# A change to a kernel

A Trainium2 kernel in raw Bass. Each change is traced through the code before it is run; then its result is given, and at the end why.

## The inputs

The reference program's inputs, by name, type and shape:

~~~text
L0_attn_X: float32 [2, 1024, 256]
L0_attn_ln_g: float32 [256]
L0_attn_ln_b: float32 [256]
L0_attn_Wq: float32 [256, 256]
L0_attn_bq: float32 [256]
L0_attn_Wk: float32 [256, 256]
L0_attn_bk: float32 [256]
L0_attn_Wv: float32 [256, 256]
L0_attn_bv: float32 [256]
L0_attn_Wo: float32 [256, 256]
L0_attn_bo: float32 [256]
L0_ffn_U: float32 [8, 256, 64]
L0_ffn_V: float32 [8, 64, 256]
L0_ffn_W1: float32 [256, 256]
L0_ffn_b1: float32 [256]
L0_ffn_W2: float32 [256, 8]
L0_ffn_b2: float32 [8]
~~~

## The kernel

This version passes the check below. Parts that the changes do not touch are left out, as marked.

~~~python
from contextlib import ExitStack
import concourse.bass as bass
from concourse import mybir
ALU = mybir.AluOpType
ACT = mybir.ActivationFunctionType
AX = mybir.AxisListType
F32 = mybir.dt.float32
BF16 = mybir.dt.bfloat16
F32R = mybir.dt.float32r
I32 = mybir.dt.int32
P = 128
HEADS = 16
DH = 16
HPG = 4
VW = 32
CHUNK = 512
TPC = CHUNK // P
LN_EPS = 1e-5
MASKED = -1e30
FLT_MAX = 3.4028235e38
RSQRT_MAGIC = float(0x5F3759DF)
DVE_RING, ACT_RING = 4, 3
STACKS = 4
PROBS = 3
TERMS, PARTS = 6, 3
ROWS = TERMS * DH
RES = 3
def max_units(tiles):
    units = []
    for t in range(tiles):
        for k0 in range(0, (t + 1) * P, CHUNK):
            w = min(CHUNK, (t + 1) * P - k0)
            n = 4 if w == P else 2 if w == 2 * P else 1
            units += [(t, k0, w, tuple(range(j, j + n)), k0 + w == (t + 1) * P) for j in range(0, HPG, n)]
    return units
def on_vector(g, unit):
    return g >= 2 and unit[4] and len(unit[3]) == 1
def block_units(tiles, g, c):
    mine = [u for u, unit in enumerate(max_units(tiles)) if unit[0] // TPC == c]
    if g == c == 0:
        mine.sort(key=lambda u: max_units(tiles)[u][3][-1] >= HPG // 2)
    return mine
def score_steps(tiles):
    return [(c, kt, max(kt * P, c * CHUNK), kt == TPC * (c + 1) - 1)
            for c in range(tiles // TPC) for kt in range(TPC * (c + 1))]
# ... lines 46 to 56 left out
    order, issued, due = [], 0, []
# ... lines 58 to 71 left out
    def target(k):
        for (k0, n0), (k1, n1) in zip(course, course[1:]):
            if k < k1:
                return n0 + (n1 - n0) * (k - k0) / (k1 - k0)
        return len(todo)
    issue_max(course[0][1])
    opening, order = order, []
# ... lines 79 to 99 left out
    for ev in order:
# ... lines 101 to 105 left out
        if pending and (ev[0] == "qk" or age > 3):
            out.append(pending)
            pending = None
        if ev[0] == "qk":
            pending, age = ("part", *ev[1:]), 0
    return out
def woven(*lists):
    at = sorted(((i + 0.5) / len(l), n, i) for n, l in enumerate(lists) for i in range(len(l)))
    return [lists[n][i] for _, n, i in at]
def program_order(batches, groups, tiles, parts):
    C = tiles // TPC
    ks, pairs = range(parts), range(0, tiles, 2)
    def chunk_tiles(c):
        return range(c * TPC, (c + 1) * TPC)
    def begin(b, c):
        return ([("xt", b, c, k) for k in ks] + [("qk", b, m, c, w) for m in ks for w in range(2)]
                + [("stack", b, 0, c)])
    def residual(b, c):
        return [("ot", b, c, k) for k in ks] + [
            ("r1", b, t) for t in pairs if t in chunk_tiles(c)] + [("ln2", b, c * TPC, TPC)]
    def mixture(b, c):
        return ([("x1t", b, c, k) for k in ks], [("h", b, c, k) for k in ks] + [("lg", b, c), ("weigh", b, c)])
    def maps(b, c):
        ts = chunk_tiles(c)
        o = [[("vx", b, t)] * (t in ts) + [("avt", b, t - 1)] * (t - 1 in ts) + [("u", b, t - 2)] * (t - 2 in ts)
             for t in range(ts[0], ts[-1] + 3)]
        return [e for part in o for e in part]
    half = len(pairs) // 2
    vs = [[("v", b, t) for t in pairs] for b in range(batches)]
    third = [[("ln3", b, c * TPC, TPC) for c in range(C)] for b in range(batches)]
    order = ([("load", 0)] + [("ln1", 0, c * TPC, TPC) for c in range(C)] + begin(0, 0) + [("stack", 0, 1, 0)]
             + begin(0, 1)[:parts] + vs[0][:2])
    for b in range(batches):
        nb = b + 1
        res = [residual(b, c) for c in range(C)]
        mix = [mixture(b, c) for c in range(C)]
        m = [maps(b, c) for c in range(C)]
        beside = {35: res[0][:parts], 36: res[0][parts:parts + 1], 37: res[0][parts + 1:-1], 38: res[0][-1:], 40: mix[0][0],
                  41: mix[0][1][:parts], 42: mix[0][1][parts:], 43: [("alpha", b, 0)] + m[0][:1], 44: m[0][1:2],
                  45: m[0][2:4], 46: m[0][4:5] + m[0][6:7], 47: m[0][5:6], 48: m[0][7:8]}
        if nb == batches:
            beside[47] = beside[47 + 1] = []
        if nb < batches:
            beside[30] = [("early", nb)]
            beside[41] = beside[41] + [("ln1", nb, 0, TPC)]
            beside[49] = [("xt", nb, 0, k) for k in ks]
            beside[43] += [("ln1", nb, TPC, TPC)]
        if b == 0:
            beside[9] = [("fold", 0)]
            for i, (name, k) in enumerate((name, k) for name in ("1", "vt") for k in ks):
                beside[24 + i] = beside.get(24 + i, []) + [("halve", 0, name, k)]
# ... lines 157 to 160 left out
            beside[k] = [("stack", b, g, c)] + beside.get(k, [])
        opening, rest = attention_order(b, groups, tiles, beside)
        qks = begin(b, 1)[parts:]
        if b == 0:
            at_split = opening.index(("split", 0, 0, 0))
            order += qks + woven(opening[:at_split], vs[0][2:3]) + [opening[at_split]] + vs[0][3:] + opening[at_split + 1:]
        else:
            order += qks[:3] + woven(qks[3:-1], before[:5], opening[:5]) + qks[-1:]
            order += woven(before[5:], opening[5:], vs[b][:1]) + third[b - 1][1:] + vs[b][1:]
        order += rest
        turned, mixed = mix[1]
        ot, (r4, r6, n) = res[1][:parts], res[1][parts:]
        if nb < batches:
            first, second = begin(nb, 0), begin(nb, 1)
            before = m[1]
            qk, (here, xt, later) = first[parts:-1], (first[-1:], second[:parts], [("stack", nb, 1, 0)])
            order += qk[:1] + ot + m[0][8:10] + [r4, r6, n] + qk[1:2] + m[0][10:11] + qk[2:3] + [("load", nb)] + turned
            order += qk[3:] + here + later + xt + mixed[:-2] + m[0][11:] + mixed[-2:] + third[b][:1] + [("alpha", b, 1)]
        else:
            order += m[0][5:6] + ot + m[0][7:8] + [r4, r6, n] + m[0][8:11] + turned + m[0][11:] + mixed
            order += [("alpha", b, 1)] + m[1][:2] + third[b][:1] + m[1][2:7] + [("ln3", b, TPC, 1)] + m[1][7:9] + [("ln3", b, TPC + 1, 1)]
            order += m[1][9:] + [("ln3", b, TPC + 2, 2)]
    return order
def block_kernel(nc, x, vecs, rows, wq, wk, wv, wo, w1, w2, vt, ut, out):
    NB, S, D = x.shape
    T = S // P
    C = S // CHUNK
    KC = D // P
    E = w2.shape[1]
    ER = vt.shape[1]
    RC = ER // P
    G = HEADS // HPG
    units, steps = max_units(T), score_steps(T)
    U, ST = len(units), len(steps)
    order = with_parts(program_order(NB, G, T, KC))
    quick = [ev for ev in order if ev == ("ln1", 0, 0, TPC) or ev[0] == "ln2"
             or ev[0] == "ln3" and ev[1] == NB - 1]
    x_v = x.rearrange("b (t p) d -> b p t d", p=P)
    out_v = out.rearrange("b (t p) d -> b p t d", p=P)
    with ExitStack() as ctx:
        def sb(name, shape, dt=F32):
            return ctx.enter_context(nc.sbuf_tensor(name, shape, dt))
        def sem(name):
            return ctx.enter_context(nc.semaphore(name))
# ... lines 205 to 207 left out
        w_1 = sb("w_1", [P, 2, KC, D], F32R)
        w_2 = sb("w_2", [P, KC, E])
        v_t = sb("v_t", [P, 2, KC, ER], F32R)
        u_t = sb("u_t", [P, RC, D])
        cols = sb("cols", [P, 5, KC])
        flat = sb("flat", [P, 2 * D + E])
        bv = sb("bv", [P, KC])
        ident = sb("ident", [P, P])
# ... lines 216 to 218 left out
        x_in = sb("x_in", [P, T, D])
        x1 = sb("x1", [P, T, D])
# ... lines 221 to 229 left out
        mres = sb("mres", [P, HPG, TPC])
        mhl = sb("mhl", [P, 2, PARTS, HPG, TPC], BF16)
        mrow = sb("mrow", [PARTS * HPG * TPC, 2, P], BF16)
        av_raw = sb("av_raw", [P, 2, CHUNK])
        rs = sb("rs", [P, TPC, HPG])
        st6 = sb("st6", [P, T, 6])
        mv = sb("mv", [P, T, 2])
        nv = sb("nv", [P, 4, TPC])
        rstd = sb("rstd", [P, T])
        eps = sb("eps", [P, 1])
        root = sb("root", [P, len(quick), 2, TPC])
        lg = sb("lg", [P, C, TPC, E])
        le = sb("le", [P, C, TPC, E])
        sm = sb("sm", [P, C, TPC])
        alpha = sb("alpha", [P, C, TPC, E])
        o_t = h_t = sb("o_t", [P, KC, CHUNK])
        x1_t = sb("x1_t", [P, 2, KC, CHUNK], F32R)
        avx = sb("avx", [P, 2, ER])
        avt = sb("avt", [P, 2, ER])
        o_sb = y = x1
# ... lines 250 to 253 left out
        xt = pr[2][:].rearrange("p (c k) s -> p c k s", c=C)
        ps = ctx.enter_context(nc.psum_tensor("ps", [P, 8, CHUNK], F32))
        values_bank = ps[:, DVE_RING + ACT_RING, :]
# ... lines 257 to 259 left out
        s_w = {n: sem(f"s_w_{n}") for n in ("qk", "v", "o", "1", "2", "vt", "ut")}
# ... lines 261 to 263 left out
        s_mask = sem("s_mask")
        s_one_minus = sem("s_one_minus")
        s_minus = sem("s_minus")
        s_ones = sem("s_ones")
        s_bo = sem("s_bo")
        s_dve = sem("s_dve")
        s_eps = sem("s_eps")
        s_variance = sem("s_variance")
        s_log = sem("s_log")
        s_root = sem("s_root")
        s_xh = sem("s_xh")
        s_act_full = sem("s_act_full")
        s_act_free = sem("s_act_free")
        s_dve_full = sem("s_dve_full")
        s_dve_free = sem("s_dve_free")
        s_weight_near = sem("s_weight_near")
        s_weight_far = sem("s_weight_far")
        s_near = sem("s_near")
        s_high = sem("s_high")
        s_mid = sem("s_mid")
# ... lines 284 to 288 left out
        s_value = sem("s_value")
        s_drain = sem("s_drain")
        s_x1 = sem("s_x1_done")
        s_logits = sem("s_logits")
        s_weighed = sem("s_weighed")
        s_y = sem("s_y")
        s_out = sem("s_out")
        def count(*kinds):
            return {ev: n + 1 for n, ev in enumerate(e for e in order if e[0] in kinds)}
        n_act = count("xt", "v", "score", "rows", "ot", "h", "avt")
        n_dve = count("qk", "fold", "max", "turn", "r1", "lg", "x1t", "vx", "u")
        n_near, n_halve, n_far = count("x1t"), count("halve"), count("far")
        n_high, n_part = count("qk"), count("part")
        n_weigh = count("weigh")
        n_variance = count("ln1", "r1", "u")
        n_root = {ev: n + 1 for n, ev in enumerate(quick)}
        def normalised(kind):
            done = [e for e in order if e[0] == kind]
            return {ev: sum(e[3] for e in done[:n + 1]) for n, ev in enumerate(done)}
        n_ln1, n_ln2, n_ln3 = normalised("ln1"), normalised("ln2"), normalised("ln3")
        n_logits = count("lg")
        n_split, n_rows = count("split"), count("rows")
        n_value, n_drain = count("value"), count("drain")
        on_diagonal = [s for s, (c, kt, q0, _) in enumerate(steps) if q0 == kt * P]
        n_causal = {ev: n + 1 for n, ev in enumerate(e for e in order if e[0] == "value" and e[3] in on_diagonal)}
        LOADS = 16 * 6
        first_unit, first_of_half = set(), {}
        for g in range(G):
            for c in range(C):
                mine = block_units(T, g, c)
                first_unit.add((g, mine[0]))
                for h in range(2):
                    u = next(u for u in mine if any(j // 2 == h for j in units[u][3]))
                    first_of_half.setdefault((g, u), []).append(h)
        def act_bank(ev):
            return ps[:, DVE_RING + (n_act[ev] - 1) % ACT_RING, :]
        def dve_bank(ev):
            return ps[:, (n_dve[ev] - 1) % DVE_RING, :]
        def probs(b, g, s):
            return pr[(n_value["value", b, g, s] - 1) % PROBS]
        def xh(b, c):
            return early_xh[c] if b else pr[0][:, 2 * c:2 * c + 2].rearrange("p h (t d) -> p (h t) d", d=D)
        def stored(b):
            return sum(ev[1] < b for ev in n_ln3)
        def part(w, c, n):
            return parts(w, c)[:, n]
        def parts(w, c):
            return qk_raw[:, w, c].bitcast(BF16).rearrange("p (n m s) -> p n m s", n=PARTS, m=KC)
        def stack_of(b, g):
            return (b * G + g) % STACKS
        def last_step(c):
            return [s for s in range(ST) if steps[s][0] == c][-1]
        def span(c):
            return slice(c * CHUNK, (c + 1) * CHUNK)
        def tile(t):
            return slice(t * P, (t + 1) * P)
        block = ctx.enter_context(nc.Block())
        @block.sync
        def _(sp):
            def weight(dst, src, name):
                sp.dma_start(dst, src.rearrange("(k p) n -> p k n", p=P)).then_inc(s_w[name], 16)
            for ev in order:
                kind, b = ev[:2]
# ... lines 352 to 409 left out
        def _(pool):
# ... lines 411 to 428 left out
            for ev in order:
# ... lines 430 to 442 left out
                if kind == "value" and ev in n_causal:
                    _, _, g, s = ev
                    q0 = steps[s][2]
                    blk = probs(b, g, s)[:, :, q0 % CHUNK:q0 % CHUNK + P]
                    pool.wait_ge(s_act_free, n_act["score", b, g, s, HPG - 1])
                    pool.affine_select(out=blk, in_=blk, compare_op=ALU.is_ge, fill=0.0, base=0,
                                       pattern=[[0, HPG], [1, P]], channel_multiplier=-1).then_inc(s_causal, 1)
        @block.scalar
        def _(act):
            nc.scalar.preload_act_table_set("natural_log_exp_and_others")
            act.wait_ge(s_one_minus, 1)
            def constant_rows(i):
                nc.scalar.activation(stk[i][ROWS:ROWS + PARTS].rearrange("p c h s -> p (c h s)").bitcast(F32),
                                     minus[ROWS:ROWS + PARTS, :].bitcast(F32).to_broadcast([PARTS, C * HPG * CHUNK // 2]),
                                     ACT.Copy).then_inc(s_minus, 1)
            constant_rows(0)
            for ev in order:
                kind, b = ev[:2]
                if ev in n_root:
                    first, second = root[:, n_root[ev] - 1, 0, :ev[3]], root[:, n_root[ev] - 1, 1, :ev[3]]
                    before = {"ln1": ev, "ln2": ("r1", b, ev[2] + ev[3] - 2), "ln3": ("u", b, ev[2] + ev[3] - 1)}[kind]
                    act.wait_ge(s_eps, 1)
                    act.wait_ge(s_variance, n_variance[before])
                    nc.scalar.activation(first, mv[:, ev[2]:ev[2] + ev[3], 1], ACT.Ln, bias=eps[:, 0:1]).then_inc(s_log, 1)
                    act.wait_ge(s_log, n_root[ev])
                    nc.scalar.activation(second, first, ACT.Exp, scale=-0.5).then_inc(s_root, 1)
                    if ev == quick[0]:
                        constant_rows(1)
                        act.wait_ge(s_cols, 16)
                if kind == "v" and b == 0 and ev[2] in (0, 2):
                    constant_rows(2 + ev[2] // 2)
                if kind == "halve":
                    _, _, name, k = ev
                    whole, split = split_weights[name]
                    act.wait_ge(s_w[name], 16)
                    nc.scalar.activation(split[:, 0, k], whole[:, k], ACT.Copy).then_inc(s_weight_near, 1)
                if kind == "x1t":
                    _, _, c, k = ev
                    act.wait_ge(s_dve_full, n_dve[ev])
                    nc.scalar.activation(x1_t[:, 0, k, :], dve_bank(ev), ACT.Copy).then_inc(s_near, 1)
                if kind in ("xt", "ot", "h"):
                    _, _, c, k = ev
                    act.wait_ge(s_act_full, n_act[ev])
                    if kind == "xt":
                        ins = nc.scalar.activation(xt[:, c, k, :], act_bank(ev), ACT.Identity,
# ... lines 488 to 490 left out
                    else:
                        ins = nc.scalar.activation(o_t[:, k, :], act_bank(ev), ACT.Copy)
                    ins.then_inc(s_act_free, 1)
                if kind == "rows":
                    _, _, g, c = ev
# ... lines 496 to 502 left out
                if kind == "v":
                    t = ev[2]
                    act.wait_ge(s_act_full, n_act[ev])
                    nc.scalar.activation(va[:, t:t + 2, :, 0:DH], act_bank(ev).rearrange("p (t h d) -> p t h d", t=2, h=HEADS),
                                         ACT.Copy).then_inc(s_act_free, 1)
                if kind == "qk":
                    _, _, m, c, w = ev
                    act.wait_ge(s_dve_full, n_dve[ev])
                    nc.scalar.activation(part(w, c, 0)[:, m], dve_bank(ev),
                                         ACT.Identity, bias=cols[:, 2 + w, m:m + 1]).then_inc(s_high, 1)
                if kind == "part":
                    _, _, m, c, w = ev
                    act.wait_ge(s_dve_free, n_dve["qk", b, m, c, w])
                    nc.scalar.activation(part(w, c, 1)[:, m], res[:, n_part[ev] % RES], ACT.Copy).then_inc(s_mid, 1)
                if kind == "score":
                    _, _, g, s, j = ev
                    c, kt, q0, _ = steps[s]
                    n = n_value["value", b, g, s]
                    if j == 0 and n > PROBS:
                        act.wait_ge(s_value, n - PROBS)
                    act.wait_ge(s_act_full, n_act[ev])
                    nc.scalar.activation(probs(b, g, s)[:, j, q0 - c * CHUNK:], act_bank(ev)[:, q0 - c * CHUNK:],
                                         ACT.Exp, scale=DH ** -0.5).then_inc(s_act_free, 1)
                if kind == "drain":
                    _, _, g, c = ev
                    act.wait_ge(s_value, n_value["value", b, g, last_step(c)])
                    n = n_drain[ev]
                    if n > 2:
                        before = [e for e in order if e[0] == "drain"][n - 3]
                        act.wait_ge(s_dve_full, n_dve["turn", *before[1:]])
                    nc.scalar.activation(av_raw[:, n % 2, :], values_bank, ACT.Copy).then_inc(s_drain, 1)
                if kind == "weigh":
                    c = ev[2]
                    act.wait_ge(s_logits, n_logits["lg", b, c])
                    nc.scalar.activation(le[:, c], lg[:, c], ACT.Exp).then_inc(s_weighed, 1)
                if kind == "avt":
                    t = ev[2]
                    act.wait_ge(s_act_full, n_act[ev])
                    if t >= 2:
                        act.wait_ge(s_dve_full, n_dve["u", b, t - 2])
                    nc.scalar.activation(avt[:, t % 2, :], act_bank(ev), ACT.Copy).then_inc(s_act_free, 1)
        @block.vector
        def _(dve):
            done = [0]
            def link(ins):
                done[0] += 1
                ins.then_inc(s_dve, 1)
                dve.wait_ge(s_dve, done[0])
            def refine_rstd(ts, ev):
                first = root[:, n_root[ev] - 1, 1, :len(ts)]
                v, t, i = (nv[:, n, :len(ts)] for n in range(3))
                span_ = slice(ts[0], ts[-1] + 1)
                link(nc.vector.tensor_scalar(v, mv[:, span_, 1], LN_EPS, None, ALU.add))
                dve.wait_ge(s_root, n_root[ev])
                link(nc.vector.tensor_tensor(t, first, first, ALU.mult))
                link(nc.vector.scalar_tensor_tensor(i, t, -0.5, v, ALU.mult, ALU.mult))
                link(nc.vector.scalar_tensor_tensor(rstd[:, span_], i, 1.5, first, ALU.add, ALU.mult))
            def make_rstd(ts):
                v, i, yy, t = (nv[:, n, :len(ts)] for n in range(4))
                span_ = slice(ts[0], ts[-1] + 1)
                link(nc.vector.tensor_scalar(v, mv[:, span_, 1], LN_EPS, None, ALU.add))
                link(nc.vector.tensor_scalar(i.bitcast(I32), v.bitcast(I32), 1, None, ALU.logical_shift_right))
                link(nc.vector.tensor_scalar(yy.bitcast(I32), i.bitcast(I32), -1.0, RSQRT_MAGIC, ALU.mult, ALU.add))
                for step in range(3):
                    link(nc.vector.tensor_tensor(t, yy, yy, ALU.mult))
                    link(nc.vector.scalar_tensor_tensor(i, t, -0.5, v, ALU.mult, ALU.mult))
                    dst = rstd[:, span_] if step == 2 else yy
                    link(nc.vector.scalar_tensor_tensor(dst, i, 1.5, yy, ALU.add, ALU.mult))
            def statistics(ts, src, ev):
                for t in ts:
                    if kind == "ln1" and b == 0 and t % 2 == 0:
                        dve.wait_ge(s_x[t // 2], 16)
                    ins = nc.vector.bn_stats(st6[:, t, :], src[:, t - ts[0], :])
                link(ins)
                for t in ts:
                    ins = nc.vector.bn_aggr(mv[:, t, :], st6[:, t, :])
                ins.then_inc(s_variance, 1)
                dve.wait_ge(s_variance, n_variance[ev])
            def normalise(ts, dst, src, sem_, ev):
                if ev in n_root:
                    refine_rstd(ts, ev)
                else:
                    make_rstd(ts)
                for t in ts:
                    nc.vector.tensor_scalar(dst[:, t - ts[0], :], src[:, t - ts[0], :], mv[:, t, 0:1], rstd[:, t:t + 1],
                                            ALU.subtract, ALU.mult).then_inc(sem_, 1)
            dve.wait_ge(s_mask, 6)
            for ev in order:
                kind, b = ev[:2]
                if kind == "ln1":
                    _, _, t, n = ev
                    if b:
                        dve.wait_ge(s_early, 16 * C * b)
                    c = t // TPC
                    src = early_x[c] if b else x_in[:, t:t + n]
                    statistics(range(t, t + n), src, ev)
                    normalise(range(t, t + n), xh(b, c), src, s_xh, ev)
                if kind == "qk":
# ... lines 601 to 607 left out
                    nc.vector.scalar_tensor_tensor(
                        res[:, n_high[ev] % RES], dve_bank(ev), cols[:, 2 + w, m:m + 1],
                        part(w, c, 0)[:, m], ALU.add, ALU.subtract).then_inc(s_dve_free, 1)
                if kind == "far":
                    _, _, name, k = ev
                    whole, split = split_weights[name]
                    dve.wait_ge(s_weight_near, n_halve["halve", *ev[1:]])
                    nc.vector.tensor_tensor(split[:, 1, k], whole[:, k], split[:, 0, k].bitcast(F32),
                                            ALU.subtract).then_inc(s_weight_far, 1)
                if kind == "x1t":
                    _, _, c, k = ev
                    dve.wait_ge(s_near, n_near[ev])
                    nc.vector.tensor_tensor(x1_t[:, 1, k, :], dve_bank(ev), x1_t[:, 0, k, :].bitcast(F32),
                                            ALU.subtract).then_inc(s_dve_free, 1)
                if kind == "fold":
                    dve.wait_ge(s_flat, 16)
                    dve.wait_ge(s_dve_full, n_dve[ev])
                    nc.vector.tensor_tensor(flat[:, D:2 * D], dve_bank(ev)[:, 0:D], flat[:, D:2 * D], ALU.add).then_inc(s_dve_free, 1)
                if kind == "max":
                    _, _, g, u = ev
                    t, k0, w, heads, _ = units[u]
                    dve.wait_ge(s_dve_full, n_dve[ev])
                    if (g, u) in first_unit and b * G + g >= 2:
                        dve.wait_ge(s_split, n_split["split", *divmod(b * G + g - 2, G), t // TPC])
                    dst = mx[:, g % 2, t // TPC, k0 // CHUNK, heads[0]:heads[-1] + 1, t % TPC]
                    if on_vector(g, units[u]):
                        nc.vector.tensor_tensor_reduce(dve_bank(ev)[:, 0:w], dve_bank(ev)[:, 0:w], causal[:, CHUNK - w:], 1.0, -FLT_MAX,
                                                       ALU.add, ALU.max, dst).then_inc(s_dve_free, 1)
                    else:
                        src = dve_bank(ev)[:, 0:len(heads) * w].rearrange("p (h k) -> p h k", k=w)
                        nc.vector.tensor_reduce(dst, src, AX.X, ALU.max).then_inc(s_dve_free, 1)
                    last_max = n_dve[ev]
                if kind == "split":
                    _, _, g, c = ev
                    dve.wait_ge(s_dve_free, last_max)
                    whole = mx[:, g % 2, c, 0]
                    if c:
                        link(nc.vector.tensor_tensor(whole, mx[:, g % 2, c, 0], mx[:, g % 2, c, 1], ALU.max))
                    if b * G + g:
                        dve.wait_ge(s_act_full, n_act["rows", *divmod(b * G + g - 1, G), c])
                    link(nc.vector.tensor_copy(mhl[:, c, 0], whole))
                    link(nc.vector.tensor_tensor(mres[:], whole, mhl[:, c, 0], ALU.subtract))
                    link(nc.vector.tensor_copy(mhl[:, c, 1], mres[:]))
                    nc.vector.tensor_tensor(mhl[:, c, 2], mres[:], mhl[:, c, 1], ALU.subtract).then_inc(s_split, 1)
                if kind == "turn":
                    _, _, g, c = ev
                    dve.wait_ge(s_dve_full, n_dve[ev])
                    if b and g == 0 and c == 0:
                        dve.wait_ge(s_out, 16 * stored(b))
                    o4 = dve_bank(ev).rearrange("p (t h v) -> p t h v", t=TPC, h=HPG)
                    link(nc.vector.reciprocal(rs[:], o4[:, :, :, DH]))
                    nc.vector.tensor_tensor(
                        o_sb[:, c * TPC:(c + 1) * TPC, g * HPG * DH:(g + 1) * HPG * DH].rearrange(
                            "p t (h d) -> p t h d", h=HPG),
                        o4[:, :, :, 0:DH], rs[:].unsqueeze(3).to_broadcast([P, TPC, HPG, DH]),
                        ALU.mult).then_inc(s_dve_free, 1)
                if kind == "r1":
                    t = ev[2]
                    dve.wait_ge(s_dve_full, n_dve[ev])
                    dve.wait_ge(s_bo, b * T + t + 2)
                    nc.vector.tensor_tensor(x_in[:, t:t + 2, :], dve_bank(ev).rearrange("p (t d) -> p t d", t=2),
                                            x_in[:, t:t + 2, :], ALU.add).then_inc(s_dve_free, 1)
                    dve.wait_ge(s_dve_free, n_dve[ev])
                    statistics((t, t + 1), x_in[:, t:t + 2], ev)
                if kind == "ln2":
                    normalise(range(ev[2], ev[2] + ev[3]), x1[:, ev[2]:ev[2] + ev[3]], x_in[:, ev[2]:ev[2] + ev[3]], s_x1, ev)
                if kind == "lg":
                    c = ev[2]
                    dve.wait_ge(s_dve_full, n_dve[ev])
                    b2 = flat[:, 2 * D:].unsqueeze(1).to_broadcast([P, TPC, E])
                    nc.vector.tensor_tensor(lg[:, c], dve_bank(ev)[:, 0:TPC * E].rearrange("p (t e) -> p t e", t=TPC), b2,
                                            ALU.add).then_inc(s_dve_free, 1)
                    dve.wait_ge(s_dve_free, n_dve[ev])
                    link(nc.vector.tensor_reduce(sm[:, c], lg[:, c], AX.X, ALU.max))
                    nc.vector.tensor_tensor(lg[:, c], lg[:, c], sm[:, c].unsqueeze(2).to_broadcast([P, TPC, E]),
                                            ALU.subtract).then_inc(s_logits, 1)
                if kind == "alpha":
                    c = ev[2]
                    dve.wait_ge(s_weighed, n_weigh["weigh", b, c])
                    link(nc.vector.tensor_reduce(sm[:, c], le[:, c], AX.X, ALU.add))
                    link(nc.vector.reciprocal(sm[:, c], sm[:, c]))
# ... lines 689 to 709 left out
        def _(pe):
            def take_act(ev):
                if n_act[ev] > ACT_RING:
                    pe.wait_ge(s_act_free, n_act[ev] - ACT_RING)
                return act_bank(ev)
            def take_dve(ev):
                if n_dve[ev] > DVE_RING:
                    pe.wait_ge(s_dve_free, n_dve[ev] - DVE_RING)
                return dve_bank(ev)
            def weights(name, b, n=16):
                if b == 0:
                    pe.wait_ge(s_w[name], n)
            def turn(bank, src, k, sem_=None, done=0):
                for i in range(TPC):
                    if sem_ is not None:
                        pe.wait_ge(sem_, done - TPC + 1 + i)
                    last = nc.tensor.transpose(bank[:, tile(i)], src[:, i, tile(k)], ident[:])
                return last
            def product(out_, lhs, rhs, n, copied=None):
                for k in range(n):
                    if copied:
                        pe.wait_ge(s_act_free, n_act[copied(k)])
                    last = nc.tensor.matmul(out_, lhs(k), rhs(k), start=(k == 0), stop=(k == n - 1))
                return last
            def part_products(out_, lhs, rhs, which, n, start=False, stop=False):
                terms = [(i, j, k) for i, j in which for k in range(n)]
                for i, j, k in terms:
                    last = nc.tensor.matmul(out_, lhs(i, k), rhs(j, k), start=start and (i, j, k) == terms[0],
                                            stop=stop and (i, j, k) == terms[-1])
                return last
            def turn_over(bank, n):
                for _ in range(n):
                    nc.tensor.matmul(bank, ident_b[:], ident_b[:].unsqueeze(1).to_broadcast([P, TPC, P]),
                                     start=True, stop=True)
# ... lines 744 to 746 left out
            for ev in order:
# ... lines 748 to 759 left out
                        by_tile = s_x1, n_ln2["ln2", b, c * TPC, TPC]
                        src = x1[:, c * TPC:(c + 1) * TPC]
                    turn(bank, src, k, *(by_tile if k == 0 else ())).then_inc(s_dve_full if kind == "x1t" else s_act_full, 1)
# ... lines 763 to 799 left out
                if kind == "rows":
                    _, _, g, c = ev
                    pe.wait_ge(s_split, n_split["split", b, g, c])
                    nc.tensor.matmul(take_act(ev)[0:PARTS * HPG * TPC, 0:P], mhl[:, c].rearrange("p a h t -> p (a h t)"),
                                     ident_b[:], start=True, stop=True).then_inc(s_act_full, 1)
                if kind == "score":
                    _, _, g, s, j = ev
                    c, kt, q0, _ = steps[s]
                    bank = take_act(ev)
                    if kt == 0 and j == 0:
                        if c and g < 2:
                            turn_over(bank, 6 if g else 13)
                        if b == c == 0:
                            pe.wait_ge(s_minus, g + 1)
                        pe.wait_ge(s_rows[c], 16 * (b * G + g + 1))
                    nc.tensor.matmul(bank[:, q0 - c * CHUNK:], stk[stack_of(b, g)][0:ROWS + PARTS, kt // TPC, j, tile(kt % TPC)],
                                     stq[stack_of(b, g)][0:ROWS + PARTS, c, j, q0 - c * CHUNK:],
                                     start=True, stop=True).then_inc(s_act_full, 1)
                if kind == "value":
                    _, _, g, s = ev
                    c, kt, q0, ends = steps[s]
                    if ev in n_causal:
                        pe.wait_ge(s_causal, n_causal[ev])
                    else:
                        pe.wait_ge(s_act_free, n_act["score", b, g, s, HPG - 1])
                    if n_value[ev] == 1:
                        pe.wait_ge(s_ones, 1)
                    if g == 0:
                        pe.wait_ge(s_act_free, n_act["v", b, kt // 2 * 2])
                    if kt == 0:
                        if n_drain["drain", b, g, c] > 1:
                            pe.wait_ge(s_drain, n_drain["drain", b, g, c] - 1)
                    for j in range(HPG):
                        last = nc.tensor.matmul(values_bank[j * VW:(j + 1) * VW, q0 - c * CHUNK:],
                                                va_rows[:, kt, (g * HPG + j) * (DH + 1):(g * HPG + j) * (DH + 1) + VW], probs(b, g, s)[:, j, q0 - c * CHUNK:],
                                                start=(kt == 0), stop=ends)
                    last.then_inc(s_value, 1)
                if kind == "turn":
                    _, _, g, c = ev
                    n = n_drain["drain", b, g, c]
                    pe.wait_ge(s_drain, n)
                    bank = take_dve(ev)
                    for i in range(TPC):
                        last = nc.tensor.transpose(bank[:, tile(i)], av_raw[:, n % 2, tile(i)], ident[:])
                    last.then_inc(s_dve_full, 1)
                if kind == "r1":
                    t = ev[2]
                    bank = take_dve(ev)
                    weights("o", b)
                    for i in range(2):
                        last = product(bank[:, i * D:(i + 1) * D], lambda k: o_t[:, k, tile((t + i) % TPC)], lambda k: w_o[:, k, :], KC,
                                       lambda k: ("ot", b, t // TPC, k))
                    last.then_inc(s_dve_full, 1)
                if kind == "h":
                    _, _, c, m = ev
                    bank = take_act(ev)
                    if b == 0:
                        pe.wait_ge(s_weight_far, n_far["far", 0, "1", KC - 1])
                    sides = lambda i, k: w_1[:, i, k, tile(m)], lambda j, k: x1_t[:, j, k, :]
                    pe.wait_ge(s_near, n_near["x1t", b, c, KC - 1])
                    part_products(bank, *sides, ((0, 0), (1, 0)), KC, start=True)
                    pe.wait_ge(s_dve_free, n_dve["x1t", b, c, KC - 1])
                    part_products(bank, *sides, ((0, 1),), KC, stop=True).then_inc(s_act_full, 1)
                if kind == "lg":
                    c = ev[2]
                    bank = take_dve(ev)
                    weights("2", b)
                    pe.wait_ge(s_act_free, n_act["h", b, c, KC - 1])
                    for i in range(TPC):
                        last = product(bank[:, i * E:(i + 1) * E], lambda k: h_t[:, k, tile(i)],
                                       lambda k: w_2[:, k, :], KC)
                    last.then_inc(s_dve_full, 1)
                if kind == "vx":
                    t = ev[2]
                    bank = take_dve(ev)
                    if b == 0:
                        pe.wait_ge(s_weight_far, n_far["far", 0, "vt", KC - 1])
                    part_products(bank, lambda i, k: x1_t[:, i, k, tile(t % TPC)], lambda j, k: v_t[:, j, k, :],
                                  ((0, 0), (0, 1), (1, 0)), KC, start=True, stop=True).then_inc(s_dve_full, 1)
# ... lines 879 to 891 left out
def kernel(**inputs):
# ... lines 893 to 897 left out
    D = x.shape[-1]
    n = D // P
    def by_pairs(v):
        return v.reshape(-1, HEADS // HPG, 2, n, DH).transpose(0, 3, 1, 2, 4).reshape(v.shape)
    def by_partition(v):
        return v.reshape(n, P).T
    vecs = np.concatenate([by_partition(v) for v in (
        a["L0_attn_ln_g"], a["L0_attn_ln_b"], by_pairs(a["L0_attn_bq"]), by_pairs(a["L0_attn_bk"]), a["L0_ffn_b1"])], axis=1)
    rows = np.concatenate([a["L0_attn_bv"], a["L0_attn_bo"], a["L0_ffn_b2"]])
    ins = {
        "x": x, "vecs": vecs, "rows": rows,
        "wq": by_pairs(a["L0_attn_Wq"]), "wk": by_pairs(a["L0_attn_Wk"]), "wv": a["L0_attn_Wv"], "wo": a["L0_attn_Wo"],
        "w1": a["L0_ffn_W1"], "w2": a["L0_ffn_W2"],
        "vt": a["L0_ffn_V"].transpose(2, 0, 1).reshape(D, -1),
        "ut": a["L0_ffn_U"].transpose(0, 2, 1).reshape(-1, D),
# ... lines 913 to 915 left out
    for name, v in ins.items():
        v = np.ascontiguousarray(v)
        arrays[f"in_{name}"] = v
        args.append(nc.dram_tensor(f"in_{name}", v.shape, mybir.dt.from_np(v.dtype), kind="ExternalInput").ap())
    out = nc.dram_tensor("out_y", x.shape, mybir.dt.from_np(x.dtype), kind="ExternalOutput").ap()
# ... lines 921 to 924 left out
~~~

## The check

Each version is built for the chip and then run in the instruction-level simulator with its race detector on. The run must end, and the outputs must be finite and agree with the reference within bounds. A version can fail by a data race, a semaphore race, a deadlock, NaN or inf, wrong values, a read of memory that it has not written, or a refusal by the build. The simulator fills memory that was never written with NaN and refuses most reads of bytes that still belong to an earlier tile. The race detector takes semaphore waits and drains, with what follows from them, as order. Queue order serves between TensorE's matmuls and transposes, except in the row-tile case below; on another engine it does not order a compute instruction's write after an earlier compute instruction's read, whatever the distance. It also counts as data races, when nothing orders them, two engines on one PSUM bank and 32-partition quadrant, reads included; two matmuls from different row tiles of one tiling mode into one bank and quadrant; and two Pool instructions in which different Q7 cores both read or both write the same 16 partitions, the cores being counted from each operand's start partition. A wait on an engine's compute instruction covers its earlier compute instructions. Most reads of SBUF or PSUM bytes last written under another tensor's name are refused, padding included.

## Change 1, to the kernel above

~~~diff
--- before.py
+++ after.py
@@ -112,6 +112,10 @@
 def woven(*lists):
     at = sorted(((i + 0.5) / len(l), n, i) for n, l in enumerate(lists) for i in range(len(l)))
     return [lists[n][i] for _, n, i in at]
+def drained_twice(b, rest, g):
+    rest = [ev for ev in rest if ev not in (("drain", b, g, 1), ("turn", b, g, 1))]
+    drain2, turn2 = ([(kind, b, p) for p in range(2)] for kind in ("drain2", "turn2"))
+    return rest + drain2, turn2
 def program_order(batches, groups, tiles, parts):
     C = tiles // TPC
     ks, pairs = range(parts), range(0, tiles, 2)
@@ -143,8 +147,6 @@
         beside = {35: res[0][:parts], 36: res[0][parts:parts + 1], 37: res[0][parts + 1:-1], 38: res[0][-1:], 40: mix[0][0],
                   41: mix[0][1][:parts], 42: mix[0][1][parts:], 43: [("alpha", b, 0)] + m[0][:1], 44: m[0][1:2],
                   45: m[0][2:4], 46: m[0][4:5] + m[0][6:7], 47: m[0][5:6], 48: m[0][7:8]}
-        if nb == batches:
-            beside[47] = beside[47 + 1] = []
         if nb < batches:
             beside[30] = [("early", nb)]
             beside[41] = beside[41] + [("ln1", nb, 0, TPC)]
@@ -167,6 +169,8 @@
         else:
             order += qks[:3] + woven(qks[3:-1], before[:5], opening[:5]) + qks[-1:]
             order += woven(before[5:], opening[5:], vs[b][:1]) + third[b - 1][1:] + vs[b][1:]
+        if nb == batches:
+            rest, turn2 = drained_twice(b, rest, groups - 1)
         order += rest
         turned, mixed = mix[1]
         ot, (r4, r6, n) = res[1][:parts], res[1][parts:]
@@ -177,8 +181,12 @@
             order += qk[:1] + ot + m[0][8:10] + [r4, r6, n] + qk[1:2] + m[0][10:11] + qk[2:3] + [("load", nb)] + turned
             order += qk[3:] + here + later + xt + mixed[:-2] + m[0][11:] + mixed[-2:] + third[b][:1] + [("alpha", b, 1)]
         else:
-            order += m[0][5:6] + ot + m[0][7:8] + [r4, r6, n] + m[0][8:11] + turned + m[0][11:] + mixed
-            order += [("alpha", b, 1)] + m[1][:2] + third[b][:1] + m[1][2:7] + [("ln3", b, TPC, 1)] + m[1][7:9] + [("ln3", b, TPC + 1, 1)]
+            ot, x1t, h, lg, weigh, alpha = ([(kind, b, p) for p in range(2)] for kind in ("ot2", "x1t2", "h2", "lg2", "weigh2", "alpha2"))
+            norm = [("ln2", b, TPC + 2 * p, 2) for p in range(2)]
+            avt2, avt3, u1, u2, u3 = m[0][7], m[0][9], m[0][8], m[0][10], m[0][11]
+            order += [*turn2, u1, *ot, r4, avt3, norm[0], r6, x1t[0], norm[1], u2, h[0], x1t[1], lg[0], weigh[0], u3, alpha[0], h[1]]
+            order += [*m[1][:1], lg[1], weigh[1], *m[1][1:2], alpha[1]]
+            order += third[b][:1] + m[1][2:7] + [("ln3", b, TPC, 1)] + m[1][7:9] + [("ln3", b, TPC + 1, 1)]
             order += m[1][9:] + [("ln3", b, TPC + 2, 2)]
     return order
 def block_kernel(nc, x, vecs, rows, wq, wk, wv, wo, w1, w2, vt, ut, out):
@@ -236,6 +244,7 @@
         mv = sb("mv", [P, T, 2])
         nv = sb("nv", [P, 4, TPC])
         rstd = sb("rstd", [P, T])
+        shift = sb("shift", [P, T])
         eps = sb("eps", [P, 1])
         root = sb("root", [P, len(quick), 2, TPC])
         lg = sb("lg", [P, C, TPC, E])
@@ -271,6 +280,7 @@
         s_variance = sem("s_variance")
         s_log = sem("s_log")
         s_root = sem("s_root")
+        s_shift = sem("s_shift")
         s_xh = sem("s_xh")
         s_act_full = sem("s_act_full")
         s_act_free = sem("s_act_free")
@@ -295,20 +305,23 @@
         s_out = sem("s_out")
         def count(*kinds):
             return {ev: n + 1 for n, ev in enumerate(e for e in order if e[0] in kinds)}
-        n_act = count("xt", "v", "score", "rows", "ot", "h", "avt")
-        n_dve = count("qk", "fold", "max", "turn", "r1", "lg", "x1t", "vx", "u")
-        n_near, n_halve, n_far = count("x1t"), count("halve"), count("far")
+        n_act = count("xt", "v", "score", "rows", "ot", "h", "avt", "ot2", "h2")
+        n_dve = count("qk", "fold", "max", "turn", "r1", "lg", "x1t", "vx", "u", "turn2", "lg2", "x1t2")
+        n_near, n_halve, n_far = count("x1t", "x1t2"), count("halve"), count("far")
         n_high, n_part = count("qk"), count("part")
-        n_weigh = count("weigh")
+        n_weigh = count("weigh", "weigh2")
         n_variance = count("ln1", "r1", "u")
         n_root = {ev: n + 1 for n, ev in enumerate(quick)}
+        shared = [ev for ev in quick if ev[1] == NB - 1 and ev[3] == 2]
+        n_shift = {ev: n + 1 for n, ev in enumerate(shared)}
         def normalised(kind):
             done = [e for e in order if e[0] == kind]
             return {ev: sum(e[3] for e in done[:n + 1]) for n, ev in enumerate(done)}
         n_ln1, n_ln2, n_ln3 = normalised("ln1"), normalised("ln2"), normalised("ln3")
-        n_logits = count("lg")
+        n_logits = count("lg", "lg2")
         n_split, n_rows = count("split"), count("rows")
-        n_value, n_drain = count("value"), count("drain")
+        n_value, n_drain = count("value"), count("drain", "drain2")
+        drains = list(n_drain)
         on_diagonal = [s for s, (c, kt, q0, _) in enumerate(steps) if q0 == kt * P]
         n_causal = {ev: n + 1 for n, ev in enumerate(e for e in order if e[0] == "value" and e[3] in on_diagonal)}
         LOADS = 16 * 6
@@ -320,6 +333,10 @@
                 for h in range(2):
                     u = next(u for u in mine if any(j // 2 == h for j in units[u][3]))
                     first_of_half.setdefault((g, u), []).append(h)
+        def turn_of(drain):
+            return (drain[0].replace("drain", "turn"), *drain[1:])
+        def pair(p):
+            return slice(2 * p * P, 2 * (p + 1) * P)
         def act_bank(ev):
             return ps[:, DVE_RING + (n_act[ev] - 1) % ACT_RING, :]
         def dve_bank(ev):
@@ -466,6 +483,11 @@
                     nc.scalar.activation(first, mv[:, ev[2]:ev[2] + ev[3], 1], ACT.Ln, bias=eps[:, 0:1]).then_inc(s_log, 1)
                     act.wait_ge(s_log, n_root[ev])
                     nc.scalar.activation(second, first, ACT.Exp, scale=-0.5).then_inc(s_root, 1)
+                    if ev in n_shift:
+                        t = ev[2] + 1
+                        src, dst, sem_ = (x_in, x1, s_x1) if kind == "ln2" else (x1, y, s_y)
+                        act.wait_ge(s_shift, n_shift[ev])
+                        nc.scalar.activation(dst[:, t, :], src[:, t, :], ACT.Identity, scale=rstd[:, t:t + 1], bias=shift[:, t:t + 1]).then_inc(sem_, 1)
                     if ev == quick[0]:
                         constant_rows(1)
                         act.wait_ge(s_cols, 16)
@@ -528,9 +550,32 @@
                     act.wait_ge(s_value, n_value["value", b, g, last_step(c)])
                     n = n_drain[ev]
                     if n > 2:
-                        before = [e for e in order if e[0] == "drain"][n - 3]
-                        act.wait_ge(s_dve_full, n_dve["turn", *before[1:]])
+                        act.wait_ge(s_dve_full, n_dve[turn_of(drains[n - 3])])
                     nc.scalar.activation(av_raw[:, n % 2, :], values_bank, ACT.Copy).then_inc(s_drain, 1)
+                if kind == "drain2":
+                    p = ev[2]
+                    act.wait_ge(s_value, n_value["value", b, G - 1, ST - 1])
+                    n = n_drain[ev]
+                    act.wait_ge(s_dve_full, n_dve[turn_of(drains[n - 3])])
+                    nc.scalar.activation(av_raw[:, n % 2, pair(p)], values_bank[:, pair(p)], ACT.Copy).then_inc(s_drain, 1)
+                if kind == "ot2":
+                    p = ev[2]
+                    act.wait_ge(s_act_full, n_act[ev])
+                    nc.scalar.activation(o_t[:, :, pair(p)], act_bank(ev).rearrange("p (k s) -> p k s", k=KC), ACT.Copy).then_inc(s_act_free, 1)
+                if kind == "x1t2":
+                    p = ev[2]
+                    act.wait_ge(s_dve_full, n_dve[ev])
+                    nc.scalar.activation(x1_t[:, 0, :, pair(p)], dve_bank(ev).rearrange("p (k s) -> p k s", k=KC), ACT.Copy).then_inc(s_near, 1)
+                if kind == "h2":
+                    p = ev[2]
+                    act.wait_ge(s_act_full, n_act[ev])
+                    for k in range(KC):
+                        ins = nc.scalar.activation(h_t[:, k, pair(p)], act_bank(ev)[:, k * 2 * P:(k + 1) * 2 * P], ACT.Relu, bias=cols[:, 4, k:k + 1])
+                    ins.then_inc(s_act_free, 1)
+                if kind == "weigh2":
+                    p = ev[2]
+                    act.wait_ge(s_logits, n_logits["lg2", b, p])
+                    nc.scalar.activation(le[:, 1, 2 * p:2 * p + 2], lg[:, 1, 2 * p:2 * p + 2], ACT.Exp).then_inc(s_weighed, 1)
                 if kind == "weigh":
                     c = ev[2]
                     act.wait_ge(s_logits, n_logits["lg", b, c])
@@ -583,10 +628,12 @@
                     refine_rstd(ts, ev)
                 else:
                     make_rstd(ts)
-                for t in ts:
+                if ev in n_shift:
+                    t = ts[-1]
+                    nc.vector.scalar_tensor_tensor(shift[:, t:t + 1], mv[:, t, 0:1], -1.0, rstd[:, t:t + 1], ALU.mult, ALU.mult).then_inc(s_shift, 1)
+                for t in ts[:1] if ev in n_shift else ts:
                     nc.vector.tensor_scalar(dst[:, t - ts[0], :], src[:, t - ts[0], :], mv[:, t, 0:1], rstd[:, t:t + 1],
                                             ALU.subtract, ALU.mult).then_inc(sem_, 1)
-            dve.wait_ge(s_mask, 6)
             for ev in order:
                 kind, b = ev[:2]
                 if kind == "ln1":
@@ -631,6 +678,7 @@
                         dve.wait_ge(s_split, n_split["split", *divmod(b * G + g - 2, G), t // TPC])
                     dst = mx[:, g % 2, t // TPC, k0 // CHUNK, heads[0]:heads[-1] + 1, t % TPC]
                     if on_vector(g, units[u]):
+                        dve.wait_ge(s_mask, 6)
                         nc.vector.tensor_tensor_reduce(dve_bank(ev)[:, 0:w], dve_bank(ev)[:, 0:w], causal[:, CHUNK - w:], 1.0, -FLT_MAX,
                                                        ALU.add, ALU.max, dst).then_inc(s_dve_free, 1)
                     else:
@@ -661,6 +709,36 @@
                             "p t (h d) -> p t h d", h=HPG),
                         o4[:, :, :, 0:DH], rs[:].unsqueeze(3).to_broadcast([P, TPC, HPG, DH]),
                         ALU.mult).then_inc(s_dve_free, 1)
+                if kind == "turn2":
+                    p = ev[2]
+                    dve.wait_ge(s_dve_full, n_dve[ev])
+                    o4 = dve_bank(ev)[:, 0:2 * P].rearrange("p (t h v) -> p t h v", t=2, h=HPG)
+                    inverse = rs[:, 2 * p:2 * p + 2]
+                    link(nc.vector.reciprocal(inverse, o4[:, :, :, DH]))
+                    nc.vector.tensor_tensor(
+                        o_sb[:, TPC + 2 * p:TPC + 2 * p + 2, (G - 1) * HPG * DH:].rearrange("p t (h d) -> p t h d", h=HPG),
+                        o4[:, :, :, 0:DH], inverse.unsqueeze(3).to_broadcast([P, 2, HPG, DH]), ALU.mult).then_inc(s_dve_free, 1)
+                if kind == "x1t2":
+                    p = ev[2]
+                    dve.wait_ge(s_near, n_near[ev])
+                    nc.vector.tensor_tensor(x1_t[:, 1, :, pair(p)], dve_bank(ev).rearrange("p (k s) -> p k s", k=KC),
+                                            x1_t[:, 0, :, pair(p)].bitcast(F32), ALU.subtract).then_inc(s_dve_free, 1)
+                if kind == "lg2":
+                    p = ev[2]
+                    mine, largest = lg[:, 1, 2 * p:2 * p + 2], sm[:, 1, 2 * p:2 * p + 2]
+                    dve.wait_ge(s_dve_full, n_dve[ev])
+                    nc.vector.tensor_tensor(mine, dve_bank(ev)[:, 0:2 * E].rearrange("p (t e) -> p t e", t=2),
+                                            flat[:, 2 * D:].unsqueeze(1).to_broadcast([P, 2, E]), ALU.add).then_inc(s_dve_free, 1)
+                    dve.wait_ge(s_dve_free, n_dve[ev])
+                    link(nc.vector.tensor_reduce(largest, mine, AX.X, ALU.max))
+                    nc.vector.tensor_tensor(mine, mine, largest.unsqueeze(2).to_broadcast([P, 2, E]), ALU.subtract).then_inc(s_logits, 1)
+                if kind == "alpha2":
+                    p = ev[2]
+                    mine, total = le[:, 1, 2 * p:2 * p + 2], sm[:, 1, 2 * p:2 * p + 2]
+                    dve.wait_ge(s_weighed, n_weigh["weigh2", b, p])
+                    link(nc.vector.tensor_reduce(total, mine, AX.X, ALU.add))
+                    link(nc.vector.reciprocal(total, total))
+                    link(nc.vector.tensor_tensor(alpha[:, 1, 2 * p:2 * p + 2], mine, total.unsqueeze(2).to_broadcast([P, 2, E]), ALU.mult))
                 if kind == "r1":
                     t = ev[2]
                     dve.wait_ge(s_dve_full, n_dve[ev])
@@ -827,8 +905,9 @@
                     if g == 0:
                         pe.wait_ge(s_act_free, n_act["v", b, kt // 2 * 2])
                     if kt == 0:
-                        if n_drain["drain", b, g, c] > 1:
-                            pe.wait_ge(s_drain, n_drain["drain", b, g, c] - 1)
+                        n = n_drain.get(("drain", b, g, c)) or n_drain["drain2", b, 0]
+                        if n > 1:
+                            pe.wait_ge(s_drain, n - 1)
                     for j in range(HPG):
                         last = nc.tensor.matmul(values_bank[j * VW:(j + 1) * VW, q0 - c * CHUNK:],
                                                 va_rows[:, kt, (g * HPG + j) * (DH + 1):(g * HPG + j) * (DH + 1) + VW], probs(b, g, s)[:, j, q0 - c * CHUNK:],
@@ -842,13 +921,48 @@
                     for i in range(TPC):
                         last = nc.tensor.transpose(bank[:, tile(i)], av_raw[:, n % 2, tile(i)], ident[:])
                     last.then_inc(s_dve_full, 1)
+                if kind == "turn2":
+                    p = ev[2]
+                    n = n_drain["drain2", b, p]
+                    pe.wait_ge(s_drain, n)
+                    bank = take_dve(ev)
+                    for i in range(2):
+                        last = nc.tensor.transpose(bank[:, tile(i)], av_raw[:, n % 2, tile(2 * p + i)], ident[:])
+                    last.then_inc(s_dve_full, 1)
+                if kind in ("ot2", "x1t2"):
+                    p = ev[2]
+                    bank = take_act(ev) if kind == "ot2" else take_dve(ev)
+                    if kind == "ot2":
+                        pe.wait_ge(s_dve_free, n_dve["turn2", b, p])
+                    else:
+                        pe.wait_ge(s_x1, n_ln2["ln2", b, TPC + 2 * p, 2])
+                    for k in range(KC):
+                        for i in range(2):
+                            last = nc.tensor.transpose(bank[:, tile(2 * k + i)], x1[:, TPC + 2 * p + i, tile(k)], ident[:])
+                    last.then_inc(s_act_full if kind == "ot2" else s_dve_full, 1)
+                if kind == "h2":
+                    p = ev[2]
+                    bank = take_act(ev)
+                    pe.wait_ge(s_near, n_near["x1t2", b, p])
+                    pe.wait_ge(s_dve_free, n_dve["x1t2", b, p])
+                    for m in range(KC):
+                        last = part_products(bank[:, m * 2 * P:(m + 1) * 2 * P], lambda i, k: w_1[:, i, k, tile(m)],
+                                             lambda j, k: x1_t[:, j, k, pair(p)], ((0, 0), (1, 0), (0, 1)), KC, start=True, stop=True)
+                    last.then_inc(s_act_full, 1)
+                if kind == "lg2":
+                    p = ev[2]
+                    bank = take_dve(ev)
+                    pe.wait_ge(s_act_free, n_act["h2", b, p])
+                    for i in range(2):
+                        last = product(bank[:, i * E:(i + 1) * E], lambda k: h_t[:, k, tile(2 * p + i)], lambda k: w_2[:, k, :], KC)
+                    last.then_inc(s_dve_full, 1)
                 if kind == "r1":
                     t = ev[2]
                     bank = take_dve(ev)
                     weights("o", b)
                     for i in range(2):
                         last = product(bank[:, i * D:(i + 1) * D], lambda k: o_t[:, k, tile((t + i) % TPC)], lambda k: w_o[:, k, :], KC,
-                                       lambda k: ("ot", b, t // TPC, k))
+                                       lambda k: ("ot2", b, t % TPC // 2) if ("ot2", b, 0) in n_act and t >= TPC else ("ot", b, t // TPC, k))
                     last.then_inc(s_dve_full, 1)
                 if kind == "h":
                     _, _, c, m = ev
~~~

### Trace

1. Hunks in order.
 - `drained_twice` drops `("drain",b,3,1)` and `("turn",b,3,1)` and adds `drain2`/`turn2` events.
 - The last batch keeps `beside[47]` and `beside[48]`, and its tail is rewritten with `ot2`, `x1t2`, `h2`, `lg2`, `weigh2`, `alpha2` and two `ln2` events of two tiles.
 - `shift` [P,T] and `s_shift` are new, the counters gain the new kinds, and `turn_of` and `pair` are added.
 - ScalarE normalises the second tile of each two-tile quick event and gets branches for the new kinds.
 - VectorE computes `shift`, does only `ts[:1]`, and its `s_mask` wait moves to the `on_vector` branch.
 - TensorE gets the new branches, a changed `s_drain` wait and a changed `r1` wait.

2. Event list. `maps(b,0)` gives vx0, vx1, avt0, vx2, avt1, u0, vx3, avt2, u1, avt3, u2, u3, at indices 0 to 11. `beside` takes 0 to 7 (u0 at 47, avt2 at 48). The tail uses indices 8, 9, 10 and 11, so nothing is lost or doubled. `m[1]` is taken as vx4, then vx5, then `[2:7]` (avt4, vx6, avt5, u4, vx7), `[7:9]` and `[9:]`: complete. attention_order is partly left out. The printed lines give the last batch the same entries at 47 and 48 as the other batches.

3. Do the bank counts match the increments? KC is 2, because D = 16*16 = 256. Per event TensorE increments `s_dve_full` once for turn2, x1t2 and lg2, and `s_act_full` once for ot2 and h2. VectorE increments `s_dve_free` once in each of turn2, x1t2 and lg2. ScalarE increments `s_act_free` once in ot2, and in h2 only on the k=1 activation, which covers k=0. Counts agree.

4. Drains. Let drain2(0) have number N and drain2(1) N+1. The slots `n % 2` differ. Drain2(0) waits for the turn of `drains[N-3]`, number N-2, in the same slot; drain2(1) waits for number N-1, `("turn",b,2,1)`. These waits cover the transposes that read the slots. Both wait for the last value step. The value at kt=0 of that chunk finds no `drain` key and waits N-1. Turn2(p) reads `tile(2p+i)`, columns 0:256 or 256:512, the half that was written.

5. VectorE turn2. The bank's 256 columns are t=2, h=4, v=32. `o_sb` takes columns 192:256 of tiles 4+2p and 5+2p, which is 4*16 wide. Is `rs` overwritten while an earlier turn still reads it? After turn (2,1) comes alpha of chunk 0, whose `link` waits on later VectorE instructions cover that read. The two turn2 parts of `rs` are disjoint.

6. ot2. TensorE waits for `s_dve_free` of turn2(p), which covers the earlier groups' turns. It writes `tile(2k+i)`, tiles 0 to 3 of one bank, and ScalarE copies them as (k s) into `o_t[:, :, pair(p)]`. `o_t` is also `h_t`: its last readers, lg of chunk 0, precede ot2 on TensorE, so `s_act_full` covers them. r4 waits for ot2(0) and r6 for ot2(1), by `t % TPC // 2`. h2(p) later overwrites `pair(p)` after a `s_act_full` that follows both r4 and r6.

7. Split normalisation, norm[0], tiles 4 and 5. ScalarE waits for `s_variance` of r4, makes Ln and Exp, then waits for `s_shift` 1. VectorE waits for `s_root`, links `rstd`, writes `shift[:,5] = -mean*rstd` and increments `s_shift`. There is no cycle, since the root comes first. ScalarE reads `x_in[:,5]`, `rstd` and `shift`, all written by VectorE instructions at or before the awaited one. Identity gives rstd*x - mean*rstd, the right value, and both operands are [P,1] fp32. It overwrites `x1[:,5]`, which ot2(0) read; ScalarE has already waited for ot2's `s_act_full`. No gap there.

8. Can `s_x1` meet its wait with the wrong increments? It rises once from VectorE (tile 4) and once from ScalarE (tile 5). If VectorE reached tile 6 first, base+2 would come without tile 5. The order is norm[0], r6, x1t2(0), norm[1]. VectorE x1t2(0) waits for `s_near`, which ScalarE gives after TensorE's transposes, which follow the wait for base+2. So tile 6's increment comes after that wait. ScalarE's tile-7 increment needs `s_shift` 2 and also comes after that wait. The suspicion falls.

9. `s_y` has the same shape in `("ln3",b,6,2)`. Its predecessors are single tiles made by VectorE, and ScalarE's increment needs `s_shift` 3, which follows them. `stored` counts one output DMA per ln3 event, so one wait at the cumulative total needs both increments. The store's own lines are left out.

10. Reuse of `shift[:,7]` and `rstd[:,7]`: ScalarE reads them in norm[1], and ln3 rewrites them. In between, VectorE x1t2(1) waits for `s_near`, downstream of TensorE's wait on `s_x1`. The same chain orders VectorE's u5 and u7 reads of `x1[:,5]` and `x1[:,7]` after ScalarE's writes.

11. x1t2 and h2. ScalarE reads the bank, then VectorE after `s_near`, so they never share it at once. `x1_t` pair(0) was last read by vx3, earlier on TensorE. h2 waits for both halves. Two groups with `start=True` share one bank; the Trainium skill's PSUM page says `first_mm` clears bits over the bank and not data, and group m=0 is finished by then. Outputs are 256 columns each, 512 in total.

12. lg2, weigh2, alpha2. `h_t` tiles 2p and 2p+1 are read after `s_act_free` of h2(p). The `lg`, `sm` and `le` slices are disjoint by p. `total` overwrites `largest` after `s_weighed`, which follows `s_logits`. vx4 and vx5 use alpha of pair 0, vx6 and vx7 pair 1; alpha2(1) precedes vx6.

13. avt3 waits for `s_dve_full` of u1, which is ahead of it; avt4 waits for u2, avt5 for u3. TensorE at ot2(0) waits only for turn2(0); at x1t2(1) only for norm[1], whose inputs come from r6. No cycle shows.

14. The moved `s_mask` wait. The one printed VectorE use of `causal` is the `tensor_tensor_reduce`, and the wait now stands just before it. Would TensorE have leaned on the early wait for `ident`? Its preamble, lines 744 to 746, is left out, so this cannot be settled; no printed line shows such a reliance.

15. Forecast: a pass. The riskiest new access is ScalarE's write of `x1[:,5]` with its shared `s_x1` increment. It is closed by `act.wait_ge(s_act_full, n_act[ev])` in ot2 and, for the count, by `dve.wait_ge(s_near, n_near[ev])` in x1t2(0) before norm[1]. The residual doubt is the moved mask wait, a possible race or unwritten read in lines left out.

Verdict before the run: it passes the check (chance of passing: 80 in 100).

### Result

The version passed the check.

## Why change 1 passed

A near version deadlocked:

~~~text
DeadlockException: Deadlock detected!
simulate(): machine quiescent with 24 timeline(s) still parked — deadlock:
  Core 0: ACT waits for PE, PE waits for ACT.
  Core 0: ACT is stuck at I-1812 (Activation, kernel.py:588): s_dve_full (Sem130) is 374 and must be >= 376. PE I-6600 (Matmult, kernel.py:810) would add 1, but comes 3 instructions after I-6594, where PE is stuck; 16 more instructions would add to it.
  Core 0: PE is stuck at I-6594 (Matmult, kernel.py:810): s_act_free (Sem129) is 439 and must be >= 441. ACT I-1812 (Activation, kernel.py:588) would add 1, but ACT is stuck at it; 8 more instructions would add to it.
  Core 0: PL is stuck at I-6772 (EventSemaphore, just afte
~~~

From that version to this one:

~~~diff
--- before.py
+++ after.py
@@ -185,5 +185,5 @@
             norm = [("ln2", b, TPC + 2 * p, 2) for p in range(2)]
             avt2, avt3, u1, u2, u3 = m[0][7], m[0][9], m[0][8], m[0][10], m[0][11]
-            order += [*turn2, avt3, *ot, r4, u1, norm[0], r6, x1t[0], norm[1], u2, h[0], x1t[1], lg[0], weigh[0], u3, alpha[0], h[1]]
+            order += [*turn2, u1, *ot, r4, avt3, norm[0], r6, x1t[0], norm[1], u2, h[0], x1t[1], lg[0], weigh[0], u3, alpha[0], h[1]]
             order += [*m[1][:1], lg[1], weigh[1], *m[1][1:2], alpha[1]]
             order += third[b][:1] + m[1][2:7] + [("ln3", b, TPC, 1)] + m[1][7:9] + [("ln3", b, TPC + 1, 1)]
~~~

Order in the last batch's tail could most easily have broken. ScalarE's `avt` branch, for t >= 2, runs `act.wait_ge(s_dve_full, n_dve["u", b, t - 2])`, so avt3 holds ScalarE until TensorE has produced u1. TensorE's r4 in turn waits, through `pe.wait_ge(s_act_free, n_act[copied(k)])`, for ScalarE's copy of ot2(0).

The near version ordered `*turn2, avt3, *ot, r4, u1`. Its message fits number by number. `s_dve_full` is 374 after turn2(1), r4 would be 375, and u1 is the 376 that ScalarE wants. `s_act_free` is 439, avt3 would be 440, and ot2(0) is the 441 that TensorE wants. The missing increment comes 3 instructions after the blocked one, as the last of r4's four matmuls does. The message does not name the events, so naming these events is a recount that fits.

The passing order is `*turn2, u1, *ot, r4, avt3`. TensorE issues u1 before any wait on ot2, and ScalarE copies both ot2 halves before avt3. By the same recount u1 is 375, ot2(0) is 440 and avt3 is 442, so the cycle is broken. The deciding rule comes from the code and message: an in-order engine must not wait for work queued behind its partner's wait, where that wait is for something at or behind this engine's own wait.

On a chip. No chip run of this version is shown, and a pass in the simulator leaves that open.

The trace in hindsight. The forecast was right. Step 13 decided it: "avt3 waits for `s_dve_full` of u1, which is ahead of it". It never joined this to r4's wait on ot2, noted in step 6, which completes the near version's cycle.

Step 13 is false in "waits only for turn2(0)": `take_act` also waits for `s_act_free` at `n_act[ev] - ACT_RING`, 437 for ot2(0). Likewise "only for norm[1]": `take_dve` adds a `s_dve_free` wait, four behind.

Step 9 is false in "Its predecessors are single tiles": `third[b][:1]`, a four-tile ln3, precedes the two single ones.

Step 11 is false in "`x1_t` pair(0) was last read by vx3": vx3 reads `tile(t % TPC)`, tile 3, which lies in pair(1). The last reader of pair(0) is vx1, also earlier on TensorE, so the ordering holds.

Steps 2 and 5 lean on the partly hidden attention_order, step 9 on hidden store lines, step 10 on the hidden `u` branch, and step 14 on the hidden preamble. The pass settles step 14's doubt for the simulator.

To carry over. When one shared event list orders several in-order engines and a change moves or adds events, pair each ScalarE wait on TensorE's output with each TensorE wait on ScalarE's copies, ring waits included. Check for each pair that the two awaited events do not both stand at or behind the other engine's wait.
